# A change to a kernel

A Trainium2 kernel in raw Bass. Each change is traced through the code before it is run; then its result is given, and at the end why.

## The inputs

The reference program's inputs, by name, type and shape:

~~~text
x: float32 [16, 512, 128]
adj: int32 [16, 512, 512]
L0_gnn_W: float32 [128, 128]
L0_gnn_a_1: float32 [128, 1]
L0_gnn_a_2: float32 [128, 1]
L0_gnn_a_12: float32 [128, 128]
L0_gnn_W_1: float32 [128, 128]
L0_gnn_W_2: float32 [128, 128]
L0_ffn_gate_w: float32 [128, 16]
L0_ffn_gate_b: float32 [16]
L0_ffn_w1: float32 [16, 128, 256]
L0_ffn_b1: float32 [16, 256]
L0_ffn_w2: float32 [16, 256, 128]
L0_ffn_b2: float32 [16, 128]
L0_ffn_gamma: float32 [128]
L0_ffn_beta: float32 [128]
~~~

## The kernel

This version passes the check below. Parts that the changes do not touch are left out, as marked.

~~~python
from contextlib import ExitStack
import concourse.bass as bass
from concourse import mybir
F32 = mybir.dt.float32
BF16 = mybir.dt.bfloat16
I32 = mybir.dt.int32
U32 = mybir.dt.uint32
ALU = mybir.AluOpType
ACT = mybir.ActivationFunctionType
AX_X = mybir.AxisListType.X
P = 128
ALPHA = 0.2
NEG_INF = -9e15
EPS = 1e-5
def graph_attention_and_routed_experts(nc, x, adj, W, a_1, a_2, a_12, W_1, W_2, gate_w, gate_b, w1, b1, w2, b2,
                                       gamma, beta, out):
    G, N, D = x.shape
    TPG = N // P
    TILES = G * TPG
    TOK = G * N
    E, _, F = w1.shape
    FC = F // P
    K = 2
    assert D == P and N == 512 and FC == 2 and E == 16
    META = 1
    ROW = D + META
    TU = 16
    XS = 28
    YS = 16
    CH = 16
    BT = 4
    WS = 12
    NB = 8
    GROUPS = ((0, 10), (10, G))
    FULL = [(g1 - g0) * N * K // P for g0, g1 in GROUPS]
    REAL = [f + E - 1 for f in FULL]
    NT = sum(REAL)
    PLACES = [f + E for f in FULL]
    XT = sum(PLACES)
    SQ = 32
    XC = [-(-p // SQ) for p in PLACES]
    assert XT % TU == 0 and PLACES[0] % TU == 0
    TURNS = XT // TU
    BATCHES = -(-NT // BT)
    PER = 8
    SG = 3
    SD = 23
    YB = 6
    AB = 2
    VB = 4
    RB = 4
    PARTS = 3
    LAST_PARTS = ((0, 2), (2, 4))
    BURST = 4
    bins = [nc.dram_tensor(f"expert_bins_{u}", (sum(PLACES[:u + 1]) * P, ROW), F32, kind="Internal").ap()
            for u in range(2)]
    results = nc.dram_tensor("expert_results", (XT * P, D), F32, kind="Internal").ap()
    bias_parts = nc.dram_tensor("bias_parts", (PARTS, E, D), BF16, kind="Internal").ap()
    with ExitStack() as ctx:
        def sb(name, shape, dt=F32):
            return ctx.enter_context(nc.sbuf_tensor(name, shape, dt))
        def sem(name):
            return ctx.enter_context(nc.semaphore(name))
        bank = [ctx.enter_context(nc.psum_tensor(f"bank{i}", [P, 512], F32)) for i in range(8)]
        ident = sb("ident", [P, P])
        ident_bf = sb("ident_bf", [P, P], BF16)
        ones_bf = sb("ones_bf", [P, P], BF16)
        before_bf = sb("before_bf", [P, P], BF16)
        expert_no = sb("expert_no", [P, E])
        tile_row = sb("tile_row", [P, XT // SQ + 2])
        ones = sb("ones", [P, P])
        half = sb("half", [P, 2 * TPG])
        W_sb = sb("W_sb", [P, D])
        a12_sb = sb("a12_sb", [P, D])
        a1_sb = sb("a1_sb", [P, 1])
        a2_sb = sb("a2_sb", [P, 1])
        WT = sb("WT", [P, D])
        a12T = sb("a12T", [P, D])
        C_sb = sb("C_sb", [P, D])
        M_sb = sb("M_sb", [P, D])
        u1 = sb("u1", [P, 1])
        u2 = sb("u2", [P, 1])
        M_rows = sb("M_rows", [P, 2])
        W21 = sb("W21", [P, 2 * D])
        gate_sb = sb("gate_sb", [P, E])
        gate_bias = sb("gate_bias", [P, E])
        w2_sb = sb("w2_sb", [P, E * FC * D])
        b1_rows = sb("b1_rows", [E * FC, P])
        b1_cols = sb("b1_cols", [P, E * FC])
        b2_rows = sb("b2_rows", [E, D])
        b2_rest = sb("b2_rest", [E, 2, D])
        b2_part = sb("b2_part", [E, PARTS, D], BF16)
        b2_sum = sb("b2_sum", [PARTS * 32, E * D], BF16)
        gamma_all = sb("gamma_all", [P, D])
        beta_all = sb("beta_all", [P, D])
        x_sb = sb("x_sb", [P, TILES, D])
        row_min = sb("row_min", [P, TPG])
        row_sum = sb("row_sum", [P, TILES])
        gap = sb("gap", [P, TPG])
        gate_tanh = sb("gate_tanh", [P, TPG])
        with ExitStack() as graph_only:
            adj_sb = graph_only.enter_context(nc.sbuf_tensor("adj_sb", [P, TPG, N], I32))
            no_edge = graph_only.enter_context(nc.sbuf_tensor("no_edge", [P, TPG, N], BF16))
            relu4 = graph_only.enter_context(nc.sbuf_tensor("relu4", [P, 2, N], F32))
            prob = graph_only.enter_context(nc.sbuf_tensor("prob", [P, TPG, N], F32))
            vh = graph_only.enter_context(nc.sbuf_tensor("vh", [P, 2, TPG, 2 * D], F32))
            z = graph_only.enter_context(nc.sbuf_tensor("z", [P, TPG, D], F32))
            z_exp = graph_only.enter_context(nc.sbuf_tensor("z_exp", [P, TPG, D], F32))
        y = sb("y", [P, YS, D])
        yy = sb("yy", [P, YB, TPG, K * D])
        acc = sb("acc", [P, AB, TPG * D])
        feat = sb("feat", [P, TPG, D])
        featT = sb("featT", [P, 2, N])
        qT = sb("qT", [P, 2, N])
        probT = sb("probT", [P, TPG, N])
        rinv = sb("rinv", [P, TPG])
        bn = sb("bn", [P, 2 * TPG, 6])
        mv = sb("mv", [P, 2 * TPG, 2])
        var_eps = sb("var_eps", [P, 2 * TPG])
        rstd = sb("rstd", [P, 2 * TPG])
        feat_shift = sb("feat_shift", [P, TPG])
        row_out = sb("row_out", [P, RB, K, TPG, ROW])
        slots = sb("slots", [P, G, TPG, K], U32)
        x2T = sb("x2T", [P, N])
        logit = sb("logit", [P, TPG, E])
        top = sb("top", [P, TPG, 8])
        top_no = sb("top_no", [P, TPG, 8], U32)
        onehot = sb("onehot", [P, TPG * K, E])
        member = sb("member", [P, TPG, E], BF16)
        over = sb("over", [P, G + 1, E])
        tail_end = sb("tail_end", [P, G + 1, E])
        seg_end = sb("seg_end", [P, G, E])
        zeros = sb("zeros", [P, E])
        over_new = sb("over_new", [P, E])
        grown_up = sb("grown_up", [P, E], I32)
        grown = sb("grown", [P, E], I32)
        past_old = sb("past_old", [P, E])
        jump = sb("jump", [P, E])
        new_end = sb("new_end", [P, E])
        from_new = sb("from_new", [P, TPG, E])
        place = sb("place", [P, TPG, E])
        jumped = sb("jumped", [P, TPG, E])
        picked = sb("picked", [P, TPG * K, E])
        passed = [sb(f"passed{u}", [SQ, XC[u], (GROUPS[u][1] - GROUPS[u][0]) * E]) for u in range(2)]
        segment = [sb(f"segment{u}", [SQ, XC[u], SQ]) for u in range(2)]
        segment_row = [sb(f"segment_row{u}", [SQ, XC[u] * SQ]) for u in range(2)]
        segment_i = sb("segment_i", [1, XT], I32)
        expert_i = sb("expert_i", [1, XT], I32)
        xg = sb("xg", [P, XS, ROW])
        xgT = sb("xgT", [P, NB, P])
        w1_cur = sb("w1_cur", [P, WS, F])
        w1_all = sb("w1_all", [P, E, F])
        hidT = sb("hidT", [P, NB, F])
        final_mv = sb("final_mv", [P, VB, TPG, 2])
        final_var = sb("final_var", [P, VB, TPG])
        final_rstd = sb("final_rstd", [P, VB, TPG])
        final_root = sb("final_root", [P, VB, TPG])
        final_half = sb("final_half", [P, VB, TPG])
        s_early, s_gnn_w, s_late, s_const = sem("early_made"), sem("gnn_weights_loaded"), sem("late_loaded"), sem("constants_made")
        s_first_w, s_gate_w = sem("first_weights_loaded"), sem("gate_weights_loaded")
        s_M, s_u1, s_W21 = sem("query_weights_made"), sem("query_bias_steps"), sem("product_weights_centred")
        s_b1, s_b1_cols = sem("b1_transposed"), sem("b1_cols_copied")
        s_wt, s_wt_sb = sem("setup_matmul_done"), sem("setup_copied")
        s_x, s_adj = [sem(f"x_loaded_{u}") for u in range(3)], sem("adj_loaded")
        s_mask = sem("mask_made")
        s_bn, s_bn1, s_bn2 = sem("first_stats_made"), sem("feat_stats_made"), sem("row_stats_made")
        s_mv1, s_mv2 = sem("feat_variances_made"), sem("row_variances_made")
        s_rs1, s_rs2 = sem("feat_rstd_made"), sem("row_rstd_made")
        s_row_out, s_row_kept, s_slots = sem("row_out_copied"), sem("row_kept"), sem("slot_steps")
        s_pow = [sem("feat_rstd_step"), sem("row_rstd_step")]
        s_feat, s_x2n = sem("feat_made"), sem("rows_made")
        s_ft, s_ft_sb = sem("featT_done"), sem("featT_copied")
        s_qt, s_qt_sb = sem("qT_done"), sem("qT_copied")
        s_logit, s_fshift = sem("logits_done"), sem("feat_shift_made")
        s_hv, s_hv_sb = sem("vh_done"), sem("vh_copied")
        s_s, s_relu, s_em, s_exp = sem("scores_done"), sem("relu_made"), sem("masked_logits_made"), sem("prob_made")
        s_pt, s_pte, s_pto = sem("probT_done"), sem("probT_even_copied"), sem("probT_odd_copied")
        s_pv, s_z, s_e = sem("pv_done"), sem("z_made"), sem("elu_exp_made")
        s_zs, s_rinv = sem("z_steps"), sem("row_sums_inverted")
        s_x2t, s_x2t_sb = sem("x2T_done"), sem("x2T_copied")
        s_gate = sem("gate_steps")
        s_member, s_rank, s_slot = sem("member_made"), sem("rank_done"), sem("slots_made")
        s_bin = [sem(f"rows_in_bins_{r}") for r in range(RB)]
        s_tab, s_tab_done = sem("table_steps"), sem("table_made")
        s_blank, s_blank_bins = sem("blank_rows_made"), [[sem(f"bins_blanked_{u}_{c}") for c in range(PLACES[u] // CH)] for u in range(2)]
        s_blank_results = sem("unused_place_blanked")
        s_xg = [sem(f"tokens_loaded_{u}") for u in range(XS // BT)]
        s_tx, s_xgt = sem("xgT_done"), sem("xgT_copied")
        s_mm1, s_hr = sem("hidden_done"), sem("hidden_relu_made")
        s_w1 = sem("expert_w1_copied")
        s_mm2, s_y = sem("expert_out_done"), sem("expert_out_made")
        s_st = [sem(f"results_stored_{u}") for u in range(SG)]
        s_place = sem("places_made")
        s_gap, s_gtanh = sem("gap_made"), sem("gate_tanh_made")
        s_yy = [sem(f"results_loaded_{u}") for u in range(YB)]
        s_fvar = sem("final_var_made")
        s_sum, s_fs, s_beta = sem("tokens_summed"), sem("final_stats"), sem("beta_added")
        s_centred, s_fmv, s_frs, s_fo = sem("final_centred"), sem("final_mean_var"), sem("final_rstd"), sem("final_made")
        s_root, s_newton = sem("final_root_made"), sem("final_rstd_steps")
        s_out = sem("out_stored")
        s_b2, s_cut, s_parts = sem("b2_loaded"), sem("b2_cut_steps"), sem("b2_parts_stored")
        s_cleared, s_b2_sum = sem("b2_sum_cleared"), sem("b2_parts_loaded")
        s_yy_late, s_half_out = sem("late_results_loaded"), sem("last_half_made")
        s_settled = {name: sem(f"waited_{name}") for name in ("Pool", "DVE")}
        def wait_for(eng, s, value):
            if not isinstance(value, int) or value > 0:
                eng.wait_ge(s, value)
        def settle(eng):
            eng.sem_inc(s_settled[eng.engine.name], 1)
        def tiles_of(array, k):
            return array[:, k * TPG:(k + 1) * TPG] if isinstance(k, int) else array[:, bass.ds(k * TPG, TPG)]
        def xg_of(k):
            return x_sb[:, k * TPG:(k + 1) * TPG, :] if isinstance(k, int) else x_sb[:, bass.ds(k * TPG, TPG), :]
        def tile_at(array, k, i):
            t = k * TPG + i
            return array[:, bass.ds(t, 1)] if not isinstance(t, int) else array[:, t:t + 1]
        class Steps:
            def __init__(self, eng, s, turn, each, done=0):
                self.eng, self.s, self.turn, self.each, self.n = eng, s, turn, each, done
            def did(self, ins):
                ins.then_inc(self.s, 1)
                self.n += 1
            def wait(self):
                self.eng.wait_ge(self.s, self.turn * self.each + self.n)
            def end(self):
                assert self.n == self.each, (self.n, self.each)
        def turns(body, after=3):
            for k in range(-2, G + after):
                body(k, k % 2, k // 2)
        def has(k, back):
            return not isinstance(k, int) or 0 <= k - back < G
        named = [0]
        def int_registers(eng, table, at, n, high):
            named[0] += 1
            regs = [eng.alloc_register(f"{table.name}_{named[0]}_{i}") for i in range(n)]
            eng.reg_load(regs, table[0:1, bass.ds(at, n)] if not isinstance(at, int) else table[0:1, at:at + n])
            out = [nc.s_assert_within(eng.snap(r), 0, high, skip_runtime_bounds_check_because="made from counts")
                   for r in regs]
            return out, regs
        class TileNumbers:
            def __init__(self, eng, table, high):
                self.eng, self.table, self.high = eng, table, high
                self.held = {}
            def fetch(self, k):
                if k >= TURNS or k in self.held:
                    return
                old = self.held.pop(k - 2, None)
                if old is not None:
                    for r in old[1]:
                        self.eng.free_register(r)
                self.held[k] = int_registers(self.eng, self.table, k * TU, TU, self.high)
            def of(self, t):
                self.fetch(t // TU)
                return self.held[t // TU][0][t % TU]
            def ahead(self, t):
                if t % TU == TU // 2:
                    self.fetch(t // TU + 1)
        LAG = 3
        def pos(t):
            return t if t < REAL[0] else t - REAL[0] + PLACES[0]
        STATS = {g: 46 + 10 * g for g in range(G - 2)}
        CENTRE = {g: n + 1 for g, n in STATS.items()}
        FINAL = {g: n + 5 for g, n in STATS.items()}
        ROOT = {g: n + 7 for g, n in STATS.items()}
        STORE = {g: n + 28 for g, n in STATS.items()}
        def graph_at(t, where):
            found = [g for g, n in where.items() if n == t]
            return found[0] if found else None
        def begun(where, end):
            return sum(n < end for n in where.values())
        def group_of(t):
            u = 0 if t < REAL[0] else 1
            return (t - REAL[0] * u + 1) // PER + u * (REAL[0] // PER + 1)
        def last_tile(g):
            u = 0 if g < GROUPS[0][1] else 1
            return min(8 * (g - GROUPS[u][0] + 1) + E - 1, REAL[u]) - 1 + REAL[0] * u
        def tiles_for_gather(g, n):
            paced = last_tile(0) + 1 + (g * TPG * K + n) // BURST * (BURST + 1)
            return min(max(last_tile(g) + 1, paced), NT)
        def last_group(g):
            return group_of(last_tile(g))
        def chunks_used(u, g):
            def upto(n):
                return -(-min(8 * n + E - 1, REAL[u]) // CH) if n else 0
            n = g - GROUPS[u][0]
            return range(upto(n), upto(n + 1))
        TOKEN_BANKS, HIDDEN_BANKS, OUT_BANKS = (4, 5), (0, 1, 2, 3), (6, 7)
        ONE_OUT = 5
        def batch(b):
            return range(BT * b, min(BT * b + BT, NT))
        def loads(b):
            u = REAL[0]
            parts = (range(BT * b, min(BT * b + BT, u)), range(max(BT * b, u), batch(b)[-1] + 1))
            return [r for r in parts if len(r)]
        def loaded(eng, b):
            ring = XS // BT
            eng.wait_ge(s_xg[b % ring], 16 * sum(len(loads(c)) for c in range(b % ring, b + 1, ring)))
        def y_slot(t):
            return (pos(t) + 1) % YS
        def slot_user(t):
            return max((o for o in range(t) if pos(o) <= pos(t) - YS), default=-1)
        def stored_as(t):
            f = 0 if t < REAL[0] else REAL[0]
            return range(t, min(t + 2, f + REAL[f > 0])) if (t - f) % 2 else range(f, f + 1) if t == f else None
        def stored(eng, q):
            done = [t for t in range(NT) if stored_as(t) and group_of(t) <= q and group_of(t) % SG == q % SG]
            eng.wait_ge(s_st[q % SG], 16 * len(done))
        def pairs(b):
            return range(2 * b, 2 * b + len(batch(b)) // 2)
        def tokens_bank(b):
            return TOKEN_BANKS[b % 2]
        def hidden_bank(p):
            return HIDDEN_BANKS[p % 4]
        def out_bank(b):
            return OUT_BANKS[0] if b < ONE_OUT else OUT_BANKS[(b - ONE_OUT + 1) % 2]
        def out_user(b):
            return b - 1 if b < ONE_OUT else -1 if b == ONE_OUT else b - 2
        def xT_of(t):
            return bank[tokens_bank(t // BT)][:, t % BT * P:(t % BT + 1) * P]
        def hidden_of(t, c):
            o = t % 2 * F + c * P
            return bank[hidden_bank(t // 2)][:, o:o + P]
        def out_psum(t):
            return bank[out_bank(t // BT)][:, t % BT * D:(t % BT + 1) * D]
        def sums_of(g):
            return acc[:, g % AB, :]
        LATE = 5
        SPLIT_AT = 9
        CUTS = 5
        GATE_STEPS, SLOT_STEPS = 3, 6
        def bin_wait(eng, g):
            if g >= 0:
                eng.wait_ge(s_bin[g % RB], 16 * K * TPG * (g // RB + 1))
        block = ctx.enter_context(nc.Block())
        @block.sync
        def _(sp):
            x_v = x.rearrange("g (i p) d -> g p i d", p=P)
            adj_v = adj.rearrange("g (i p) j -> g p i j", p=P)
            def bcast(v, n):
                return v.rearrange("(a n) -> a n", a=1).to_broadcast((P, n))
            def load_x(g):
                sp.dma_start(xg_of(g), x_v[g]).then_inc(s_x[g % 3], 16)
            def load_adj(g):
                wait_for(sp, s_mask, g)
                sp.dma_start(adj_sb[:, :, :], adj_v[g]).then_inc(s_adj, 16)
            def blank(u, c):
                at = (c * CH + (PLACES[0] if u else 0)) * P
                sp.dma_start(bins[u][at:at + CH * P, :].rearrange("(p t) r -> p t r", p=P),
                             xg[:, 0:CH, :]).then_inc(s_blank_bins[u][c], 16)
            load_x(0)
            sp.dma_start(a2_sb[:, :], a_2).then_inc(s_first_w, 16)
            sp.dma_start(a1_sb[:, :], a_1).then_inc(s_first_w, 16)
            load_adj(0)
            load_x(1)
            sp.dma_start(gate_sb[:, :], gate_w).then_inc(s_gate_w, 16)
            sp.dma_start(gate_bias[:, :], bcast(gate_b, E)).then_inc(s_gate_w, 16)
            load_x(2)
            sp.wait_ge(s_blank, 1)
            blank(0, 0)
            sp.dma_start(results[REAL[0] * P:PLACES[0] * P, :], xg[:, 0, 0:D]).then_inc(s_blank_results, 16)
            for g in range(1, G):
                load_adj(g)
                if g in (1, 3, 5, 7, 9):
                    blank(0, (g + 1) // 2)
                if g in (10, 11, 13, 15):
                    blank(1, (g - 9) // 2 if g > 10 else 0)
                if g + 2 < G:
                    load_x(g + 2)
                if g == 2:
                    sp.dma_start(b1_rows[:, :], b1.rearrange("e (c p) -> (e c) p", p=P)).then_inc(s_late, 16)
                    sp.dma_start(gamma_all[:, :], bcast(gamma, D)).then_inc(s_late, 16)
                    sp.dma_start(beta_all[:, :], bcast(beta, D)).then_inc(s_late, 16)
                if g == 4:
                    sp.dma_start(w2_sb[:, :].rearrange("p (a d) -> p a d", d=D),
                                 w2.rearrange("e (c p) d -> p (e c) d", p=P)).then_inc(s_late, 16)
                if g == 4:
                    sp.dma_start(b2_rows[:, :], b2).then_inc(s_b2, 16)
                if g == 6:
                    sp.dma_start(w1_all[:, :, :], w1.rearrange("e p f -> p e f")).then_inc(s_late, 16)
                if g == SPLIT_AT + 2:
                    sp.wait_ge(s_cut, CUTS)
                    sp.dma_start(bias_parts.rearrange("j e d -> e j d"), b2_part[:, :, :]).then_inc(s_parts, 16)
                if g == SPLIT_AT + 3:
                    sp.wait_ge(s_parts, 16)
                    sp.wait_ge(s_cleared, 1)
                    for j in range(PARTS):
                        sp.dma_start(b2_sum[32 * j:32 * j + 1, :],
                                     bias_parts[j:j + 1].rearrange("j e d -> j (e d)")).then_inc(s_b2_sum, 16)
            out_v = out.rearrange("g (i p) d -> g p i d", p=P)
            def store(g):
                sp.wait_ge(s_fo, g + 1)
                sp.dma_start(out_v[g], xg_of(g)).then_inc(s_out, 16)
            def load_tokens(b):
                for r in loads(b):
                    u = 0 if r[0] < REAL[0] else 1
                    if r[0] in (0, REAL[0]):
                        for g in range(GROUPS[u][1] - RB, GROUPS[u][1]):
                            bin_wait(sp, g)
                    wait_for(sp, s_y, r[-1] - XS + 1)
                    v = r[0] % XS
                    sp.dma_start(xg[:, v:v + len(r), :],
                                 bins[u][pos(r[0]) * P:(pos(r[-1]) + 1) * P, :].rearrange("(t p) r -> p t r", p=P)).then_inc(
                        s_xg[r[0] // BT % (XS // BT)], 16)
            def store_results(t):
                r = stored_as(t)
                if r:
                    sp.wait_ge(s_y, r[-1] + 1)
                    v = y_slot(t)
                    sp.dma_start(results[pos(t) * P:(pos(r[-1]) + 1) * P, :].rearrange("(t p) d -> p t d", p=P),
                                 y[:, v:v + len(r), :]).then_inc(s_st[group_of(t) % SG], 16)
            for n in range(NT + SD):
                if n < NT and n % BT == 0:
                    load_tokens(n // BT)
                if n >= SD:
                    store_results(n - SD)
                if graph_at(n, STORE) is not None:
                    store(graph_at(n, STORE))
            for g in range(begun(STORE, NT + SD), G - 1):
                store(g)
            for c, (i0, i1) in enumerate(LAST_PARTS):
                sp.wait_ge(s_half_out, c + 1)
                sp.dma_start(out_v[G - 1][:, i0:i1, :], xg_of(G - 1)[:, i0:i1, :]).then_inc(s_out, 16)
            sp.wait_ge(s_out, 16 * (G + 1))
        @block.gpsimd
        def _(pool):
            nc.gpsimd.memset(ident[:, :], 0.0)
            nc.gpsimd.memset(before_bf[:, :], 1.0)
            nc.gpsimd.memset(ones_bf[:, :], 1.0)
            nc.gpsimd.memset(ones[:, :], 1.0)
            nc.gpsimd.memset(half[:, :], -0.5).then_inc(s_early, 1)
            pool.wait_ge(s_early, 1)
            nc.gpsimd.affine_select(ident[:, :], ident[:, :], [[-1, P]], ALU.not_equal, 1.0, base=0,
                                    channel_multiplier=1)
            nc.gpsimd.affine_select(before_bf[:, :], before_bf[:, :], [[1, P]], ALU.is_gt, 0.0, base=0,
                                    channel_multiplier=-1).then_inc(s_early, 1)
            pool.wait_ge(s_early, 2)
            nc.gpsimd.tensor_copy(ident_bf[:, :], ident[:, :])
            nc.gpsimd.iota(expert_no[:, :], [[1, E]], base=0, channel_multiplier=0,
                           allow_small_or_imprecise_dtypes=True)
            for u in range(2):
                at = XC[0] * u
                last = nc.gpsimd.iota(tile_row[:, at:at + XC[u]], [[P * SQ, XC[u]]], base=u * PLACES[0] * P,
                                      channel_multiplier=P, allow_small_or_imprecise_dtypes=True)
            last.then_inc(s_const, 1)
            def rstds(o, n, made, done):
                pool.wait_ge(made, n)
                settle(pool)
                nc.gpsimd.tensor_scalar(var_eps[:, o:o + TPG], mv[:, o:o + TPG, 1:2].rearrange("p a b -> p (a b)"), EPS,
                                        None, ALU.add).then_inc(s_pow[o // TPG], 1)
                pool.wait_ge(s_pow[o // TPG], n)
                if o == 0:
                    wait_for(pool, s_feat, n - 1)
                nc.gpsimd.tensor_tensor(rstd[:, o:o + TPG], var_eps[:, o:o + TPG], half[:, o:o + TPG],
                                        ALU.pow).then_inc(done, 1)
            def scatter_row(g, i, j):
                r = g % RB
                u = 0 if g < GROUPS[0][1] else 1
                if i == 0 and j == 0:
                    for c in chunks_used(u, g):
                        pool.wait_ge(s_blank_bins[u][c], 16)
                nc.gpsimd.indirect_dma_start(bins[u], bass.IndirectOffsetOnAxis(ap=slots[:, g, i, j:j + 1], axis=0),
                                             row_out[:, r, j, i, :], None).then_inc(s_bin[r], 16)
            def after_masked(k, i):
                if has(k, 0):
                    pool.wait_ge(s_em, k * TPG + i + 1)
            def after_prob(k, n):
                if has(k, 0):
                    pool.wait_ge(s_exp, k * TPG + n)
            def body(k, b, h):
                if k == 1:
                    nc.gpsimd.memset(b2_sum[:, :], 0.0).then_inc(s_cleared, 1)
                if k == G + 1:
                    rstds(TPG, k - 1, s_mv2, s_rs2)
                if has(k, 4):
                    pool.wait_ge(s_slot, k - 3)
                    pool.wait_ge(s_row_out, k - 3)
                    settle(pool)
                    scatter_row(k - 4, 0, 0)
                    after_masked(k, 0)
                    scatter_row(k - 4, 0, 1)
                    after_prob(k, 1)
                    scatter_row(k - 4, 1, 0)
                    after_masked(k, 1)
                    scatter_row(k - 4, 1, 1)
                if has(k, -2):
                    rstds(0, k + 3, s_mv1, s_rs1)
                if has(k, 4):
                    scatter_row(k - 4, 2, 0)
                if has(k, 2) and k <= G:
                    rstds(TPG, k - 1, s_mv2, s_rs2)
                if has(k, 4):
                    after_masked(k, 2)
                    scatter_row(k - 4, 2, 1)
                    after_masked(k, 3)
                    scatter_row(k - 4, 3, 0)
                    after_prob(k, 3)
                    scatter_row(k - 4, 3, 1)
            turns(body, 4)
            def gather_results(g):
                b, q = g % YB, last_group(g)
                for old in range(last_group(g - 1) + 1 if g else 0, q + 1):
                    stored(pool, old)
                wait_for(pool, s_sum, g - YB + 1)
                rows = (pos(max(t for t in range(NT) if group_of(t) == q)) + 1) * P
                for i in range(TPG):
                    for j in range(K):
                        pool.wait_ge(s_y, tiles_for_gather(g, i * K + j))
                        done = s_yy_late if g == G - 1 and i >= LAST_PARTS[1][0] else s_yy[b]
                        nc.gpsimd.indirect_dma_start(yy[:, b, i, j * D:(j + 1) * D], None, results[0:rows, :],
                                                     bass.IndirectOffsetOnAxis(ap=slots[:, g, i, j:j + 1],
                                                                               axis=0)).then_inc(done, 16)
            pool.wait_ge(s_blank_results, 16)
            for g in range(G):
                gather_results(g)
        @block.scalar
        def _(act):
            act.dma_start(W_sb[:, :], W).then_inc(s_first_w, 16)
            act.dma_start(a12_sb[:, :], a_12).then_inc(s_first_w, 16)
            act.preload_act_table(ACT.Exp)
            act.dma_start(W21[:, 0:D], W_2).then_inc(s_gnn_w, 16)
            act.dma_start(W21[:, D:2 * D], W_1).then_inc(s_gnn_w, 16)
            def copied(ins):
                ins.then_inc(s_wt_sb, 1)
            act.wait_ge(s_wt, 1)
            copied(nc.scalar.copy(WT[:, :], bank[0][:, 0:P]))
            copied(nc.scalar.copy(a12T[:, :], bank[0][:, P:2 * P]))
            act.wait_ge(s_wt, 2)
            copied(nc.scalar.copy(C_sb[:, :], bank[1][:, 0:D]))
            copied(nc.scalar.copy(u1[:, :], bank[1][:, D:D + 1]))
            copied(nc.scalar.copy(u2[:, :], bank[1][:, D + 1:D + 2]))
            def pt_copy(g, i):
                n = g * TPG + i
                act.wait_ge(s_pt, n + 1)
                wait_for(act, s_pv, n + 1 - TPG)
                nc.scalar.copy(probT[:, i, :], bank[2 + i % 2][:, :]).then_inc(s_pto if i % 2 else s_pte, 1)
            def relu(k, i):
                act.wait_ge(s_s, k * TPG + i + 1)
                nc.scalar.activation(relu4[:, i % 2, :], bank[i % 2][:, :], ACT.Relu, scale=4.0).then_inc(s_relu, 1)
            def exps(k, i):
                act.wait_ge(s_em, k * TPG + i + 1)
                nc.scalar.activation(prob[:, i, :], prob[:, i, :], ACT.Exp, bias=row_min[:, i:i + 1], scale=-1.0,
                                     accum_out=tile_at(row_sum, k, i)).then_inc(s_exp, 1)
            def elu_exp(g):
                act.wait_ge(s_z, g + 1)
                nc.scalar.activation(z_exp[:, :, :], z[:, :, :], ACT.Exp).then_inc(s_e, 1)
            def rows_copy(g):
                act.wait_ge(s_x2t, g + 1)
                nc.scalar.copy(x2T[:, :], bank[7][:, :]).then_inc(s_x2t_sb, 1)
            def products_copy(k, b):
                for pair in range(2):
                    act.wait_ge(s_hv, 2 * k + pair + 1)
                    if pair == 0:
                        wait_for(act, s_z, k - 1)
                    nc.scalar.copy(vh[:, b, 2 * pair:2 * pair + 2, :].rearrange("p a b -> p (a b)"),
                                   bank[4 + pair][:, :]).then_inc(s_hv_sb, 1)
            def features_copy(g, b):
                act.wait_ge(s_ft, g + 1)
                nc.scalar.activation(featT[:, b, :], bank[4][:, :], ACT.Identity, bias=ones[:, 0:1]).then_inc(s_ft_sb, 1)
            def queries_copy(g, b):
                act.wait_ge(s_qt, g + 1)
                if g == 0:
                    act.wait_ge(s_u1, 2)
                nc.scalar.activation(qT[:, b, :], bank[5][:, :], ACT.Identity, bias=u1[:, :]).then_inc(s_qt_sb, 1)
            def rows_out(g):
                act.wait_ge(s_x2n, g + 1)
                nc.scalar.copy(row_out[:, g % RB, 1, :, 0:D], row_out[:, g % RB, 0, :, 0:D]).then_inc(s_row_out, 1)
            def features(g):
                act.wait_ge(s_fshift, g + 1)
                wait_for(act, s_ft, g)
                for c in range(TPG):
                    last = nc.scalar.activation(feat[:, c, :], x_sb[:, g * TPG + c, :], ACT.Identity,
                                                bias=feat_shift[:, c:c + 1], scale=rstd[:, c:c + 1])
                last.then_inc(s_feat, 1)
            def gate_weights(g):
                act.wait_ge(s_gap, g + 1)
                nc.scalar.activation(gate_tanh[:, :], gap[:, :], ACT.Tanh, scale=-0.5).then_inc(s_gtanh, 1)
                act.wait_ge(s_gtanh, g + 1)
                for j in range(K):
                    nc.scalar.activation(row_out[:, g % RB, j, :, D:D + 1].rearrange("p a b -> p (a b)"), gate_tanh[:, :],
                                         ACT.Identity, bias=ones[:, 0:1], scale=1.0 - 2.0 * j)
            def body(k, b, h):
                if has(k, 0):
                    relu(k, 0)
                if has(k, 1):
                    pt_copy(k - 1, 0)
                if has(k, 0):
                    relu(k, 1)
                    exps(k, 0)
                if has(k, 3):
                    rows_copy(k - 3)
                if has(k, 1):
                    pt_copy(k - 1, 1)
                if has(k, 0):
                    products_copy(k, b)
                if has(k, 1):
                    pt_copy(k - 1, 2)
                    pt_copy(k - 1, 3)
                if has(k, 2):
                    elu_exp(k - 2)
                if has(k, 0):
                    exps(k, 1)
                    relu(k, 2)
                if has(k, -1):
                    features_copy(k + 1, 1 - b)
                if has(k, 3):
                    gate_weights(k - 3)
                    rows_out(k - 3)
# ... lines 608 to 619 left out
            def tokens_copy(b):
                act.wait_ge(s_tx, b + 1)
                wait_for(act, s_mm1, 2 * b - 2)
                n, o = len(batch(b)), BT * b % NB
                nc.scalar.copy(xgT[:, o:o + n, :].rearrange("p a d -> p (a d)"),
                               bank[tokens_bank(b)][:, 0:n * P]).then_inc(s_xgt, 1)
            def hidden_relu(p):
                act.wait_ge(s_mm1, p + 1)
                wait_for(act, s_mm2, p // 2 - 1)
                for t in (2 * p, 2 * p + 1):
                    e = experts.of(pos(t))
                    for c in range(FC):
                        r = nc.scalar.activation(hidT[:, t % NB, c * P:(c + 1) * P], hidden_of(t, c), ACT.Relu,
                                                 bias=b1_cols[:, bass.ds(e * FC + c, 1)])
                r.then_inc(s_hr, 1)
                for t in (2 * p, 2 * p + 1):
                    experts.ahead(pos(t))
            def final_root_of(g):
                act.wait_ge(s_fvar, g + 1)
                nc.scalar.activation(final_root[:, g % VB, :], final_var[:, g % VB, :], ACT.Sqrt).then_inc(s_root, 1)
# ... lines 640 to 656 left out
            for b in range(1, BATCHES):
# ... lines 658 to 672 left out
                for t in batch(b):
                    if graph_at(t, ROOT) is not None:
                        final_root_of(graph_at(t, ROOT))
            for g in range(begun(ROOT, NT), G - 1):
                final_root_of(g)
            for c, (i0, i1) in enumerate(LAST_PARTS):
# ... lines 679 to 682 left out
        def _(pe):
            mm = nc.tensor.matmul
            def keep_warm(n):
                for _ in range(n):
                    mm(bank[7][:, 0:P], ident[:, :], ident[:, :], start=True, stop=True)
# ... lines 688 to 702 left out
            def prob_transposes(g, i):
                pe.wait_ge(s_exp, g * TPG + i + 1)
                wait_for(pe, s_pto if i % 2 else s_pte, g * 2 + i // 2)
                for c in range(TPG):
                    last = nc.tensor.transpose(bank[2 + i % 2][:, c * P:(c + 1) * P], prob[:, i, c * P:(c + 1) * P],
                                               ident[:, :])
                last.then_inc(s_pt, 1)
            def scores(k, b, i):
                if i == 0:
                    pe.wait_ge(s_mask, k + 1)
                    pe.wait_ge(s_qt_sb, k + 1)
                wait_for(pe, s_em, k * TPG + i - 1)
                mm(bank[i % 2][:, :], ident_bf[:, :], no_edge[:, i, :], start=True, stop=False)
                mm(bank[i % 2][:, :], qT[:, b, i * P:(i + 1) * P], featT[:, b, :], start=False, stop=True).then_inc(s_s, 1)
            def values(g, b, i):
                if i == 0:
                    wait_for(pe, s_z, g)
                    pe.wait_ge(s_hv_sb, 2 * g + 2)
                pe.wait_ge(s_pto if i % 2 else s_pte, g * 2 + i // 2 + 1)
                for c in range(TPG):
                    last = mm(bank[6][:, i * P:(i + 1) * P], probT[:, i, c * P:(c + 1) * P], vh[:, b, c, 0:D],
                              start=(c == 0), stop=(c == TPG - 1))
                last.then_inc(s_pv, 1)
            def ranks(g):
                pe.wait_ge(s_member, g + 1)
                for a in range(TPG + 1):
                    o = bank[7][:, E * (a + 1):E * (a + 2)]
                    for c in range(a):
                        last = mm(o, ones_bf[:, :], member[:, c, :], start=(c == 0), stop=(a == TPG and c == a - 1))
                    if a < TPG:
                        last = mm(o, before_bf[:, :], member[:, a, :], start=(a == 0), stop=True)
                last.then_inc(s_rank, 1)
            def features_products(k, b):
                pe.wait_ge(s_ft_sb, k + 1)
                pe.wait_ge(s_qt_sb, k + 1)
                if k == 0:
                    pe.wait_ge(s_W21, 1)
                for i in range(TPG):
                    last = mm(bank[4 + i // 2][:, (i % 2) * 2 * D:(i % 2 + 1) * 2 * D],
                              featT[:, b, i * P:(i + 1) * P], W21[:, :], start=True, stop=True)
                    if i % 2:
                        last.then_inc(s_hv, 1)
            def rows_transposes(g):
                pe.wait_ge(s_x2n, g + 1)
                wait_for(pe, s_slot, g)
                for c in range(TPG):
                    last = nc.tensor.transpose(bank[7][:, c * P:(c + 1) * P], row_out[:, g % RB, 0, c, 0:D], ident[:, :])
                last.then_inc(s_x2t, 1)
            def logits(g):
                pe.wait_ge(s_x2t_sb, g + 1)
                if g == 0:
                    pe.wait_ge(s_gate_w, 16 * 2)
                for c in range(TPG):
                    last = mm(bank[7][:, E * (c + 1):E * (c + 2)], x2T[:, c * P:(c + 1) * P], gate_sb[:, :],
                              start=True, stop=True)
                last.then_inc(s_logit, 1)
            def features_transposes(g):
                pe.wait_ge(s_feat, g + 1)
                wait_for(pe, s_hv_sb, 2 * g - 1)
                for i in range(TPG):
                    last = nc.tensor.transpose(bank[4][:, i * P:(i + 1) * P], feat[:, i, :], ident[:, :])
                last.then_inc(s_ft, 1)
            def queries(g, b):
                pe.wait_ge(s_ft_sb, g + 1)
                wait_for(pe, s_hv_sb, 2 * g)
                mm(bank[5][:, :], M_sb[:, :], featT[:, b, :], start=True, stop=True).then_inc(s_qt, 1)
            def query_sums():
                pe.wait_ge(s_M, 3)
                mm(bank[0][:, 0:1], M_sb[:, :], ones[:, 0:1], start=True, stop=True).then_inc(s_wt, 1)
# ... lines 772 to 821 left out
            def tokens_transposes(b):
                if b < 2:
                    pe.wait_ge(*graph_reads[tokens_bank(b)])
                wait_for(pe, s_xgt, b - 1)
                loaded(pe, b)
                for t in batch(b):
                    last = nc.tensor.transpose(xT_of(t), xg[:, t % XS, 0:D], ident[:, :])
                last.then_inc(s_tx, 1)
            def first(b):
                pe.wait_ge(s_xgt, b + 1)
                for p in pairs(b):
                    if p < 4:
                        pe.wait_ge(*graph_reads[hidden_bank(p)])
                    wait_for(pe, s_hr, p - 3)
                    pe.wait_ge(s_w1, 2 * p + 2)
                    for t in (2 * p, 2 * p + 1):
                        for c in range(FC):
                            m1 = mm(hidden_of(t, c), w1_cur[:, t % WS, c * P:(c + 1) * P], xgT[:, t % NB, :], start=True,
                                    stop=True)
                    m1.then_inc(s_mm1, 1)
            def second(b):
                if out_user(b) < 0:
                    pe.wait_ge(*graph_reads[out_bank(b)])
                else:
                    pe.wait_ge(s_y, BT * out_user(b) + BT)
                for t in batch(b):
                    e = experts.of(pos(t))
# ... lines 849 to 891 left out
        def _(dve):
            V = nc.vector
            def xt(k, i):
                t = k * TPG + i
                return x_sb[:, t, :] if isinstance(t, int) else x_sb[:, bass.ds(t, 1), :].rearrange("p a d -> p (a d)")
            def mask(k):
                dve.wait_ge(s_adj, 16 * (k + 1))
                wait_for(dve, s_s, k * TPG)
                V.tensor_scalar(no_edge[:, :, :], adj_sb[:, :, :], 0.0, NEG_INF, ALU.is_le, ALU.mult).then_inc(s_mask, 1)
            def stats(k, o, s_stats, s_made):
                settle(dve)
                for i in range(TPG):
                    last = V.bn_stats(bn[:, o + i, :], xt(k, i))
                last.then_inc(s_stats, 1)
                dve.wait_ge(s_stats, k + 1)
                settle(dve)
                for i in range(TPG):
                    last = V.bn_aggr(mv[:, o + i, :], bn[:, o + i, :])
                last.then_inc(s_made, 1)
            V.memset(mv[:, :, :], 1.0).then_inc(s_bn, 1)
            dve.wait_ge(s_bn, 1)
            def scores(k, i):
                dve.wait_ge(s_relu, k * TPG + i + 1)
                wait_for(dve, s_pt, (k - 1) * TPG + i + 1)
                settle(dve)
                V.tensor_tensor_reduce(prob[:, i, :], bank[i % 2][:, :], relu4[:, i % 2, :], -ALPHA, 3e38,
                                       ALU.add, ALU.min, row_min[:, i:i + 1]).then_inc(s_em, 1)
            def inverse_sums(g):
                dve.wait_ge(s_exp, (g + 1) * TPG)
                V.reciprocal(rinv[:, :], tiles_of(row_sum, g)).then_inc(s_rinv, 1)
            def elu_parts(g, b):
                dve.wait_ge(s_rinv, g + 1)
                dve.wait_ge(s_pv, (g + 1) * TPG)
                for i in range(TPG):
                    last = V.scalar_tensor_tensor(out=z[:, i, :], in0=bank[6][:, i * P:(i + 1) * P],
                                                  scalar=rinv[:, i:i + 1], in1=vh[:, b, i, D:2 * D], op0=ALU.mult,
                                                  op1=ALU.add)
                last.then_inc(s_z, 1)
            def elu_sum(g):
                zs = Steps(dve, s_zs, g, 2)
                dve.wait_ge(s_z, g + 1)
                zs.did(V.scalar_tensor_tensor(out=xg_of(g), in0=z[:, :, :], scalar=0.0, in1=xg_of(g),
                                              op0=ALU.max, op1=ALU.add))
                dve.wait_ge(s_e, g + 1)
                zs.wait()
                zs.did(V.scalar_tensor_tensor(out=xg_of(g), in0=z_exp[:, :, :], scalar=1.0, in1=xg_of(g),
                                              op0=ALU.min, op1=ALU.add))
                zs.wait()
                zs.end()
            def feature_shift(g):
                dve.wait_ge(s_rs1, g + 1)
                wait_for(dve, s_feat, g)
                V.scalar_tensor_tensor(out=feat_shift[:, :], in0=mv[:, 0:TPG, 0:1].rearrange("p a b -> p (a b)"), scalar=-1.0,
                                       in1=rstd[:, 0:TPG], op0=ALU.mult, op1=ALU.mult).then_inc(s_fshift, 1)
            def rows(g):
                dve.wait_ge(s_rs2, g + 1)
                bin_wait(dve, g - RB)
                for i in range(TPG):
                    last = V.tensor_scalar(row_out[:, g % RB, 0, i, 0:D], xt(g, i), mv[:, TPG + i, 0:1],
                                           rstd[:, TPG + i:TPG + i + 1], ALU.subtract, ALU.mult)
                last.then_inc(s_x2n, 1)
            def query_weights():
                dve.wait_ge(s_wt_sb, 5)
                dve.wait_ge(s_wt, 3)
                V.tensor_reduce(M_rows[:, 0:1], bank[2][:, 0:D], AX_X, ALU.add).then_inc(s_M, 1)
                dve.wait_ge(s_M, 1)
                V.tensor_scalar(M_rows[:, 1:2], M_rows[:, 0:1], u2[:, 0:1], -1.0 / D, ALU.subtract, ALU.mult).then_inc(s_M, 1)
                dve.wait_ge(s_M, 2)
                V.tensor_scalar(M_sb[:, :], bank[2][:, 0:D], M_rows[:, 1:2], None, ALU.add).then_inc(s_M, 1)
            def query_bias():
                dve.wait_ge(s_wt, 4)
                V.scalar_tensor_tensor(out=u1[:, :], in0=bank[1][:, 2 * D:2 * D + 1], scalar=-1.0 / D, in1=u1[:, :],
                                       op0=ALU.mult, op1=ALU.add).then_inc(s_u1, 1)
                V.scalar_tensor_tensor(out=W21[:, :], in0=bank[3][:, 0:2 * D], scalar=-1.0 / D, in1=W21[:, :],
                                       op0=ALU.mult, op1=ALU.add).then_inc(s_W21, 1)
                dve.wait_ge(s_wt, 5)
                dve.wait_ge(s_u1, 1)
                V.tensor_tensor(u1[:, :], u1[:, :], bank[0][:, 0:1], ALU.subtract).then_inc(s_u1, 1)
            def first_stats(g):
                dve.wait_ge(s_x[g % 3], 16 * (g // 3 + 1))
                stats(g, 0, s_bn1, s_mv1)
# ... lines 973 to 985 left out
            def body(k, b, h):
# ... lines 987 to 1023 left out
                if has(k, 3):
                    slot(k - 3)
                if has(k, 2) and k < G:
                    rows(k - 2)
                if k == G - 2:
# ... lines 1029 to 1036 left out
            def gate(g):
# ... lines 1038 to 1045 left out
                for i in range(TPG):
                    last = V.max(top[:, i, :], logit[:, i, :])
                s.did(last)
                s.wait()
# ... lines 1050 to 1064 left out
            def slot(g):
                s, u = Steps(dve, s_slots, g, SLOT_STEPS), 0 if g < GROUPS[0][1] else 1
                counted = bank[7][:, (TPG + 1) * E:(TPG + 2) * E]
                def each(a):
                    return a.rearrange("p (a e) -> p a e", a=1).to_broadcast((P, TPG, E))
# ... lines 1070 to 1092 left out
                if g + 1 < GROUPS[u][1]:
                    V.tensor_tensor(tail_end[:, g + 1, :], tail_end[:, g, :], new_end[:, :], ALU.max)
                s.wait()
                V.tensor_tensor(place[:, :, :], place[:, :, :], jumped[:, :, :], ALU.add).then_inc(s_place, 1)
# ... lines 1097 to 1125 left out
            def weights_copy(t):
                e = experts.of(pos(t))
                wait_for(dve, s_mm1, (t - WS) // 2 + 1)
                V.tensor_copy(w1_cur[:, t % WS, :], w1_all[:, bass.ds(e, 1), :].rearrange("p a f -> p (a f)")).then_inc(s_w1, 1)
            def weights_copies(b):
                for t in batch(b):
                    weights_copy(t)
                    experts.ahead(pos(t))
# ... lines 1134 to 1142 left out
            def add_beta(g):
                V.scalar_tensor_tensor(out=xg_of(g), in0=xg_of(g), scalar=-1.0,
                                       in1=beta_all[:, :].rearrange("p (a d) -> p a d", a=1).to_broadcast((P, TPG, D)),
                                       op0=ALU.add, op1=ALU.add).then_inc(s_beta, 1)
            def out_of(t):
                v = t % XS
                dve.wait_ge(s_mm2, t // BT + 1)
                o = slot_user(t)
                if o >= 0 and (slot_user(t - 1) < 0 or group_of(o) != group_of(slot_user(t - 1))):
                    stored(dve, group_of(o))
                V.scalar_tensor_tensor(out=y[:, y_slot(t), :], in0=out_psum(t), scalar=xg[:, v, D:D + 1], in1=xg[:, v, 0:D],
                                       op0=ALU.mult, op1=ALU.add).then_inc(s_y, 1)
            def final_stats(g):
                dve.wait_ge(s_yy[g % YB], 16 * TPG * K * (g // YB + 1))
                wait_for(dve, s_fo, g - AB + 1)
                V.tensor_tensor(sums_of(g).rearrange("p (a d) -> p a d", a=TPG), yy[:, g % YB, :, 0:D], yy[:, g % YB, :, D:2 * D],
                                ALU.add).then_inc(s_sum, 1)
                dve.wait_ge(s_sum, g + 1)
                for i in range(TPG):
                    r = V.bn_stats(bn[:, i, :], sums_of(g)[:, i * P:(i + 1) * P])
                r.then_inc(s_fs, 1)
            def final_variance(g):
                dve.wait_ge(s_fs, g + 1)
                for i in range(TPG):
                    r = V.bn_aggr(final_mv[:, g % VB, i, :], bn[:, i, :])
                r.then_inc(s_fmv, 1)
            def variance_eps(g):
                dve.wait_ge(s_fmv, g + 1)
                V.tensor_scalar(final_var[:, g % VB, :], final_mv[:, g % VB, :, 1:2].rearrange("p a b -> p (a b)"), K * K * EPS,
                                None, ALU.add).then_inc(s_fvar, 1)
            def centre(g):
                for i in range(TPG):
                    o = sums_of(g)[:, i * P:(i + 1) * P]
                    r = V.scalar_tensor_tensor(out=o, in0=o, scalar=final_mv[:, g % VB, i, 0:1], in1=gamma_all[:, :],
                                               op0=ALU.subtract, op1=ALU.mult)
                r.then_inc(s_centred, 1)
            def final_sum(g):
                dve.wait_ge(s_frs, g + 1)
                dve.wait_ge(s_centred, g + 1)
                dve.wait_ge(s_beta, g + 1)
                for i in range(TPG):
                    r = V.scalar_tensor_tensor(out=xt(g, i), in0=sums_of(g)[:, i * P:(i + 1) * P],
                                               scalar=final_rstd[:, g % VB, i:i + 1], in1=xt(g, i), op0=ALU.mult, op1=ALU.add)
                r.then_inc(s_fo, 1)
# ... lines 1187 to 1212 left out
            stats(g, TPG, s_bn2, s_mv2)
            for t in range(NT):
                b = t // BT
                if t % BT == 0:
# ... lines 1217 to 1227 left out
                if t == 17:
                    tile_table(1)
                if 18 <= t < 18 + 2 * G and t % 2:
                    add_beta((t - 18) // 2)
                if graph_at(t, STATS) is not None:
                    final_stats(graph_at(t, STATS))
                    final_variance(graph_at(t, STATS))
                    variance_eps(graph_at(t, STATS))
                if graph_at(t, CENTRE) is not None:
                    centre(graph_at(t, CENTRE))
# ... lines 1238 to 1240 left out
            def last_part(c, i0, i1):
# ... lines 1242 to 1285 left out
                r.then_inc(s_half_out, 1)
            first, centred, ended = begun(STATS, NT), begun(CENTRE, NT), begun(FINAL, NT)
            for g in range(ended, G - 1):
                if g >= first:
# ... lines 1290 to 1298 left out
_INS = ["x", "adj", "L0_gnn_W", "L0_gnn_a_1", "L0_gnn_a_2", "L0_gnn_a_12", "L0_gnn_W_1", "L0_gnn_W_2", "L0_ffn_gate_w",
        "L0_ffn_gate_b", "L0_ffn_w1", "L0_ffn_b1", "L0_ffn_w2", "L0_ffn_b2", "L0_ffn_gamma", "L0_ffn_beta"]
def kernel(**inputs):
# ... lines 1302 to 1307 left out
    for name in _INS:
        a = _np.ascontiguousarray(inputs[name])
        arrays[f"in_{name}_dram"] = a
        args.append(nc.dram_tensor(f"in_{name}_dram", a.shape, _mybir.dt.from_np(a.dtype), kind="ExternalInput").ap())
    out = nc.dram_tensor("out_0_dram", arrays["in_x_dram"].shape, _mybir.dt.float32, kind="ExternalOutput").ap()
# ... lines 1313 to 1316 left out
~~~

## The check

Each version is built for the chip and then run in the instruction-level simulator with its race detector on. The run must end, and the outputs must be finite and agree with the reference within bounds. A version can fail by a data race, a semaphore race, a deadlock, NaN or inf, wrong values, a read of memory that it has not written, or a refusal by the build. The simulator fills memory that was never written with NaN and refuses most reads of bytes that still belong to an earlier tile.

## Change 1, to the kernel above

~~~diff
--- before.py
+++ after.py
@@ -51,7 +51,7 @@
     RB = 4
     PARTS = 3
     LAST_PARTS = ((0, 2), (2, 4))
-    BURST = 4
+    PAUSE_BEHIND, PAUSE, PAUSED = (0, 1), 280, 11
     bins = [nc.dram_tensor(f"expert_bins_{u}", (sum(PLACES[:u + 1]) * P, ROW), F32, kind="Internal").ap()
             for u in range(2)]
     results = nc.dram_tensor("expert_results", (XT * P, D), F32, kind="Internal").ap()
@@ -191,6 +191,7 @@
         s_mm2, s_y = sem("expert_out_done"), sem("expert_out_made")
         s_st = [sem(f"results_stored_{u}") for u in range(SG)]
         s_place = sem("places_made")
+        s_pause = sem("pauses_over")
         s_gap, s_gtanh = sem("gap_made"), sem("gate_tanh_made")
         s_yy = [sem(f"results_loaded_{u}") for u in range(YB)]
         s_fvar = sem("final_var_made")
@@ -258,7 +259,7 @@
         LAG = 3
         def pos(t):
             return t if t < REAL[0] else t - REAL[0] + PLACES[0]
-        STATS = {g: 46 + 10 * g for g in range(G - 2)}
+        STATS = {g: 48 + 12 * g for g in range(G - 2)}
         CENTRE = {g: n + 1 for g, n in STATS.items()}
         FINAL = {g: n + 5 for g, n in STATS.items()}
         ROOT = {g: n + 7 for g, n in STATS.items()}
@@ -274,9 +275,6 @@
         def last_tile(g):
             u = 0 if g < GROUPS[0][1] else 1
             return min(8 * (g - GROUPS[u][0] + 1) + E - 1, REAL[u]) - 1 + REAL[0] * u
-        def tiles_for_gather(g, n):
-            paced = last_tile(0) + 1 + (g * TPG * K + n) // BURST * (BURST + 1)
-            return min(max(last_tile(g) + 1, paced), NT)
         def last_group(g):
             return group_of(last_tile(g))
         def chunks_used(u, g):
@@ -460,6 +458,16 @@
                         pool.wait_ge(s_blank_bins[u][c], 16)
                 nc.gpsimd.indirect_dma_start(bins[u], bass.IndirectOffsetOnAxis(ap=slots[:, g, i, j:j + 1], axis=0),
                                              row_out[:, r, j, i, :], None).then_inc(s_bin[r], 16)
+                if g >= G - 4:
+                    if g == G - 4 and i == 0 and j == 0:
+                        pool.wait_ge(s_mask, G)
+                    pause(j)
+            pauses = [0]
+            def pause(j):
+                if j in PAUSE_BEHIND:
+                    wait_for(pool, s_pause, pauses[0])
+                    nc.gpsimd.memset(adj_sb[:, 0, 0:PAUSE], 0).then_inc(s_pause, 1)
+                    pauses[0] += 1
             def after_masked(k, i):
                 if has(k, 0):
                     pool.wait_ge(s_em, k * TPG + i + 1)
@@ -504,11 +512,13 @@
                 rows = (pos(max(t for t in range(NT) if group_of(t) == q)) + 1) * P
                 for i in range(TPG):
                     for j in range(K):
-                        pool.wait_ge(s_y, tiles_for_gather(g, i * K + j))
+                        pool.wait_ge(s_y, min(last_tile(g) + 1 + i * K + j, NT))
                         done = s_yy_late if g == G - 1 and i >= LAST_PARTS[1][0] else s_yy[b]
                         nc.gpsimd.indirect_dma_start(yy[:, b, i, j * D:(j + 1) * D], None, results[0:rows, :],
                                                      bass.IndirectOffsetOnAxis(ap=slots[:, g, i, j:j + 1],
                                                                                axis=0)).then_inc(done, 16)
+                        if g < PAUSED:
+                            pause(j)
             pool.wait_ge(s_blank_results, 16)
             for g in range(G):
                 gather_results(g)
~~~

### Trace

1. The diff, hunk by hunk.
   - Constants: `BURST` goes, and `PAUSE_BEHIND, PAUSE, PAUSED = (0, 1), 280, 11` arrives.
   - One new semaphore, `s_pause`.
   - `STATS` moves from `46 + 10 * g` to `48 + 12 * g`. `CENTRE`, `FINAL`, `ROOT` and `STORE` follow it.
   - `tiles_for_gather` is removed.
   - `scatter_row` gains `pool.wait_ge(s_mask, G)` once and a `pause(j)` behind each scatter with `g >= G - 4`. `pause` does a Pool memset of `adj_sb[:, 0, 0:280]`.
   - `gather_results` waits on `min(last_tile(g) + 1 + i * K + j, NT)`, and calls `pause(j)` after each gather with g < 11.

2. Numbers. Blanking up to g == 15 suggests G = 16. FULL = [80, 48], REAL = [95, 63], NT = 158, PLACES = [96, 64], XT = 160, which satisfies the assert on 16. `last_tile(0)` = min(8 + 15, 95) - 1 = 22, `last_tile(1)` = 30, `last_tile(9)` = 94, `last_tile(10)` = 95 + 22 = 117.

3. Can the moved `STATS` deadlock against the new gather wait? DVE reaches `final_stats(0)` at t = 48 and needs all eight gathers of graph 0. The last of those waits for s_y >= 30, which t = 29 supplies. For g = 9, STATS is 156 and the gathers need at most s_y 95 + 7 = 102. For g = 10, STATS is 168, past NT, so it falls into the tail counted by `begun`. The ring of `yy` asks at g = 6 for s_sum >= 1, given at t = 48. No cycle there.

4. Does the moved `STORE` hold up SP? `store(0)` is at n = 76 and waits for s_fo >= 1, made around DVE t = 53. By n = 76, before that store, SP has run `store_results` up to t = 53 and token loads up to tile 76. DVE can therefore get to t = 53. The distance is the same for each g, so this closes. `acc` with AB = 2: FINAL of g - 2 is 53 + 12(g - 2), before 48 + 12g.

5. Are gathered rows stored when the pacing goes? `stored(pool, old)` still runs for each group up to `last_group(g)`, and the s_y value is never below `last_tile(g) + 1` (capped by NT). Pacing was an extra delay only, so its removal loses no row.

6. Is the memset legal? It is Pool on SBUF, int32, 280 elements inside the 512-wide row. `pause` and `pauses` are defined before `turns(body, 4)` runs, so the closure resolves. The count is s_pause +1 per memset, and the wait before memset n is for n, so Pool's memsets are ordered among themselves.

7. Who owns those bytes? `adj_sb` is entered on `graph_only`, whose `with` block ends after `z_exp`, before `y = sb("y", [P, YS, D])`. The tensor is deallocated at that exit, and later allocations take the space. Sizes per partition: `adj_sb` 4·512·4 = 8192; `no_edge` 4096; `relu4` 4096; `prob` 8192; `vh` 8192; `z` and `z_exp` 2048 each. Then `y` is 16·128·4 = 8192, `yy` is 6·4·256·4 = 24576 = 4096 + 4096 + 8192 + 8192, and `acc` is 4096 = 2048 + 2048. The three later buffers tile the freed region exactly, so `y` lies on `adj_sb`.
   The memset covers 280·4 = 1120 bytes: `y` slots 0 and 1 whole (512 each) and 96 bytes of slot 2.

8. When is `y` live against the scatter pauses? `y_slot(t)` is `(pos(t) + 1) % 16`, so tile 0 writes slot 1 and tile 1 slot 2. `s_mask >= G` shows only that DVE has finished reading `adj_sb` as the adjacency. `load_tokens(0)` waits through `bin_wait` for graphs 6 to 9 only, so tile 0 does not wait for the scatters of graphs 12 to 15. Pool is still scattering graph G - 1 at k = G + 3, after DVE's `slot(G - 1)`. `out_of(0)` waits for s_mm2 and has no older slot user (`slot_user` is -1). The printed waits give no order between that write and the last scatter pauses.

9. The gather pauses, graph 0: Pool waits for s_y >= 23 to 30 and for stores of groups up to `last_group(0)` = 23 // 8 = 2, thus t <= 22. Slots 0, 1 and 2 then hold tiles 15, 16 and 17, all stored. The next users are t = 31, 32 and 33. DVE at t = 31 waits, in `out_of`, for s_mm2 and for the store of the slot's old tile. It does not wait on `s_pause`, a name new in this diff and waited on only inside `pause`. The first wait on graph 0's gathers is at t = 48. So the Pool memset and DVE's write of `y[:, 0, :]` are unordered.

10. Graph 1: the gather n = 1 waits for s_y >= 32, so tile 31 has just been written to slot 0. Stores waited for reach group 31 // 8 = 3, thus t <= 30. `stored_as(31)` is tiles 31 and 32, whose store waits for s_y >= 33 and reads slots 0 and 1. The memset behind gather n = 1 writes zeros over slot 0 before or while that DMA reads it. Nothing orders the two, and tile 31's result may be lost.

11. Could engine order save it? The Trainium skill's overview says the engines run in parallel and synchronise only through semaphores. Pool, DVE and the DMA store here share none that covers the memset. SBUF has no arbitration to help: the shared port lock is about time, not ordering.

12. Weighing. The build has nothing printed against it, and the waits of steps 3 and 4 do not cycle. The memset over `y` is an unordered write against `out_of` and `store_results`, present in the scatter phase and on every graph up to 10. Zeros in stored results would be the later consequence, with the detector meeting the conflict first. The forecast is a data race on the bytes `adj_sb` shares with `y`.

Verdict before the run: it fails with a data race (chance of passing: 6 in 100).

### Result

The version failed with a data race.

~~~text
RaceCondition: Single-core race (core 0)
WRITE(y) without proper synchronization with prior op WRITE(adj_sb) which is Pool instruction #191, but this WRITE is only synchronized with Pool instructions through #185.
Prior Instruction I-1041 :  PL Memset wait:S[pauses_over]>=7 out=[dt.int32@adj_sb_set:[[2048, 128], [1, 280]]] mode=Const constant=0  update:S[pauses_over]++1
Current Instruction I-14348 : DVE TensorScalarPtr wait:S[expert_out_done]>=1 out=[dt.float32@y_set+128:[[2048, 128], [1, 128]]] in=[dt.float32@bank6_set:[[512, 128], [1, 128]], dt.float32@xg_set+128:[[3612, 128], [1, 1]], dt.float32@xg_set:[[3612, 128], [1, 128]]] op0=AluOpType.mult reverse0=False op1=AluOpType.add reverse1=False apply_transpose=False is_tensor_scalar_addr=False is_scalar_tensor_tensor=True is_tensor_tensor_scan=False negate_second_output=False  update:S[expert_out_made]++1
~~~

## Trying a fix

Step 8 found it: Pool #191 waits for `pauses_over` 7, so it is the eighth pause, behind graph 12's last scatter; the DVE write at `y_set+128` is slot 1, `out_of(0)`. Private memory outside `graph_only` removes this overlap and those of steps 9 and 10.

~~~diff
--- before.py
+++ after.py
@@ -157,4 +157,5 @@
         final_root = sb("final_root", [P, VB, TPG])
         final_half = sb("final_half", [P, VB, TPG])
+        pause_sb = sb("pause_sb", [P, PAUSE], I32)
         s_early, s_gnn_w, s_late, s_const = sem("early_made"), sem("gnn_weights_loaded"), sem("late_loaded"), sem("constants_made")
         s_first_w, s_gate_w = sem("first_weights_loaded"), sem("gate_weights_loaded")
@@ -467,5 +468,5 @@
                 if j in PAUSE_BEHIND:
                     wait_for(pool, s_pause, pauses[0])
-                    nc.gpsimd.memset(adj_sb[:, 0, 0:PAUSE], 0).then_inc(s_pause, 1)
+                    nc.gpsimd.memset(pause_sb[:, :], 0).then_inc(s_pause, 1)
                     pauses[0] += 1
             def after_masked(k, i):
~~~

Only the pauses write `pause_sb`, and `s_pause` orders them, so no access to `y` can meet them. Pause length and places stay. The new tensor takes 1120 bytes per partition; the printed tensors total about 205.5 thousand bytes against about 212,800 usable, so it fits. What remains is a second fault hidden behind the first, in the unpaced gathers or the moved `STATS` tail; steps 3 to 5 found none, but part of the tail is left out. Chance of passing: 88 in 100.

The patched version passed the check.

The pass confirms that private bytes for the memset close the fault, and it bears out the forecast on space and the `STATS` tail; the patched version was not run on a chip. The patch cures the fault and gives up nothing of the change. `pool.wait_ge(s_mask, G)` stays though `pause_sb` no longer needs it. No run tested the removal of `tiles_for_gather` alone.

## Why change 1 failed

The rule comes from the message and from the Trainium skill's overview, which calls unsynchronised access to the same memory by independent engines a real hazard. `s_mask` lets Pool start after DVE has read the adjacency, but it does not make a later writer follow Pool. Before the change no Pool instruction wrote `adj_sb`, and DVE's own mask read ended its use. A late memset could zero a result on a chip (not run).

The trace in hindsight. The forecast of the trace was right. Steps 7 and 8 decided it, and both hold.

One small slip, step 4: "token loads up to tile 76"; at n = 76 `load_tokens(19)` loads tiles 76 to 79. The conclusion stands.

Steps 9 and 10 name a second conflict, in the gather phase. The failing run stopped before it, so it was not seen by itself; the patched version lacks it, since only the pauses write `pause_sb`. Step 8 spoke of printed waits, and `body` is partly left out; the message settles that doubt. The pass supports steps 3 and 4 on deadlock.

To carry over. When a delay or dummy write is aimed at a buffer whose allocation scope has closed, work out which later buffer takes those bytes, and look for waits that order the dummy write against that buffer's writes and reads, at a point where those bytes hold nothing still needed. A wait for the old buffer's readers does not supply that order.
